# A change to a kernel

A Trainium2 kernel in raw Bass. Each change is traced through the code before it is run; then its result is given, and at the end why.

## The inputs

From the reference program:

~~~python
kernel_name = 'mk_conv_preact_d2_conv_nhwc128_r4_1607e8'
~~~

The reference program's inputs, by name, type and shape:

~~~text
x: float32 [1, 96, 96, 32]
L0_conv_mask: float32 [1, 96, 96]
L0_conv_ln_gamma: float32 [32]
L0_conv_ln_beta: float32 [32]
L0_conv_w_bias: float32 [4, 32]
L0_conv_wq: float32 [4, 32, 32]
L0_conv_wk: float32 [4, 32, 32]
L0_conv_wv: float32 [4, 32, 32]
L0_conv_wg: float32 [4, 32, 32]
L0_conv_bg: float32 [4, 32]
L0_conv_wo: float32 [32, 128]
L0_conv_bo: float32 [32]
L1_conv_mask: float32 [1, 96, 96]
L1_conv_ln_in_w: float32 [32]
L1_conv_ln_in_b: float32 [32]
L1_conv_a_g_w: float32 [32, 32]
L1_conv_a_g_b: float32 [32]
L1_conv_a_p_w: float32 [32, 32]
L1_conv_a_p_b: float32 [32]
L1_conv_b_g_w: float32 [32, 32]
L1_conv_b_g_b: float32 [32]
L1_conv_b_p_w: float32 [32, 32]
L1_conv_b_p_b: float32 [32]
L1_conv_g_w: float32 [32, 32]
L1_conv_g_b: float32 [32]
L1_conv_ln_out_w: float32 [32]
L1_conv_ln_out_b: float32 [32]
L1_conv_z_w: float32 [32, 32]
L1_conv_z_b: float32 [32]
~~~

## The kernel

This version passes the check below. Parts that the changes do not touch are left out, as marked.

~~~python
from contextlib import ExitStack
import concourse.bass as bass
from concourse import mybir
N = 96
C = 32
H = 4
HD = H * C
COPIES = 4
P = 128
TOKENS = N * N
GROUP = 4
BLOCKS = N // GROUP
GN = GROUP * N
# ... lines 14 to 20 stand in the diff
BANK = 512
QUADS = BLOCKS // 4
TRIO = 3
SETS = BLOCKS // TRIO
MASKED = 3
TRI_BANKS = C // GROUP
FIRST_STACK = 4
# ... lines 28 to 31 left out
def triangle_kernel(nc, x, mask0, gamma0, beta0, w_bias, wq, wk, wv, wg, bg, wo, bo,
# ... lines 33 to 40 left out
    with ctx:
        def sb(name, shape, dt=f32):
            return ctx.enter_context(nc.sbuf_tensor(name, shape, dt))
        def sem(name):
            return ctx.enter_context(nc.semaphore(name))
        maps = sb("maps", [N, 3, BLOCKS, GROUP, C])
        xt = maps[:, 0]
        res = sb("res", [N, BLOCKS, GROUP, C])
        work = maps[:, 1]
        square = maps[:, 2]
        gate_sb = sb("gate_sb", [N, BLOCKS, GROUP, C])
        x_stack = sb("x_stack", [P, GROUP, BLOCKS, N], f32r)
        ident = sb("ident", [P, P])
# ... lines 54 to 84 left out
        wv_st = sb("wv_st", [P, HD], f32r)
        wg_st = sb("wg_st", [P, HD], f32r)
# ... lines 87 to 90 left out
        wo_t = sb("wo_t", [HD, C])
        tri_z = sb("tri_z", [P, GROUP, C])
        tri_b = sb("tri_b", [P, PW + C], f32r)
        rows_hi = sb("rows_hi", [2, PW + C], f32r)
        lo_row = sb("lo_row", [2, 1])
        ones_r = sb("ones_r", [P, N], f32r)
# ... lines 97 to 103 stand in the diff
        bias_lo = sb("bias_lo", [P, 2, GROUP, H, N], f32r)
# ... lines 105 to 113 stand in the diff
        SHARED = max(3 * BLOCKS * N, 2 * C * N + BLOCKS * N)
        shared = sb("shared", [P, SHARED])
        x_t = shared[:, 0:BLOCKS * N].rearrange("p (b j) -> p b j", j=N)
        raw_t = x_t
        centered_t = shared[:, BLOCKS * N:2 * BLOCKS * N].rearrange("p (b j) -> p b j", j=N)
        squares_t = shared[:, 2 * BLOCKS * N:3 * BLOCKS * N].rearrange("p (b j) -> p b j", j=N)
        x_parts = shared[:, BLOCKS * N:3 * BLOCKS * N].rearrange("p (t b j) -> p t b j", t=2, j=N)
        ab = shared[0:N, 0:2 * C * N].rearrange("k (i t h) -> k i t h", t=2, h=C)
        zn_t = shared[:, 2 * C * N:2 * C * N + BLOCKS * N].rearrange("p (b j) -> p b j", j=N)
        tn_t = zn_t
        def by_blocks(v):
            return v.rearrange("j b f c -> j (b f c)").rearrange("j (b c f) -> j b c f", c=C, f=GROUP)
        def by_layer(v, layer):
            return v.rearrange("j b f c -> j b c f") if layer else by_blocks(v)
# ... lines 128 to 136 stand in the diff
        wg_wide = w_fourfold[:, (H + 1) * HD:(H + 2) * HD]
        free = g_sb.rearrange("p s f n -> p (s f n)")
        z_const = free[0:N, 0:HD]
        z_centering = free[:, HD:2 * HD]
# ... lines 141 to 163 stand in the diff
        weights_loaded = sem("weights_loaded")
        weights2_loaded = sem("weights2_loaded")
        ident_zeroed = sem("ident_zeroed")
        ident_made = sem("ident_made")
# ... lines 168 to 181 left out
        biased = sem("biased")
# ... lines 183 to 218 left out
        stacked_more = sem("stacked_more")
        bias_mm = sem("bias_mm")
        bias_copied = sem("bias_copied")
        bias_spread = sem("bias_spread")
        bias_ready = sem("bias_ready")
        bias_copy = sem("bias_copy")
        u_done = sem("u_done")
# ... lines 226 to 233 stand in the diff
        max_ready = sem("max_ready")
        exp_done = sem("exp_done")
        rden_ready = sem("rden_ready")
        probs_ready = sem("probs_ready")
        t_done = sem("t_done")
        t_ready = sem("t_ready")
        pv_done = sem("pv_done")
        o_ready = sem("o_ready")
        y_done = sem("y_done")
        y_added = sem("y_added")
# ... lines 244 to 255 left out
            return v.rearrange("(o c) -> o c", o=1)
        def need(eng, s, value):
            if value > 0:
                eng.wait_ge(s, value)
# ... lines 260 to 280 stand in the diff
            return (q + 4 * layer) % 8
        Z_AFTER = 5
# ... lines 283 to 289 stand in the diff
            return banks[GROUP * (n % 2) + f]
        def projections(n, at):
            first = GROUP * (n % 2)
            outs = psum[0:N, first * BANK:(first + GROUP) * BANK].rearrange("p (f x) -> p f x", f=GROUP)[:, :, 0:TRIO * PW]
            return outs.rearrange("p f (b c) -> p f b c", b=TRIO)[:, :, :, at]
        def trio(n):
            return slice(TRIO * n, TRIO * n + TRIO)
        def z_bank(q):
            return banks[4 + q] if q < 4 else banks[q - 2]
        def store(eng, f, quads):
            at = slice(4 * quads[0], 4 * quads[-1] + 4)
            eng.dma_start(out[0, f * BLOCKS:(f + 1) * BLOCKS][at].rearrange("b j c -> j b c"),
                          square[:, at, f, :]).then_inc(stored, 16)
        inverse = tok[:, 3].rearrange("j b f -> j (b f)").rearrange("j (f b) -> j b f", f=GROUP)
        def scale_gates(eng, q):
            at = slice(4 * q, 4 * q + 4)
            return eng.tensor_tensor(gate_sb[:, at], gate_sb[:, at], inverse[:, at].unsqueeze(3).to_broadcast([N, 4, GROUP, C]),
                                     ALU.mult)
        def add_residual(eng, q):
            at = slice(4 * q, 4 * q + 4)
# ... lines 310 to 312 left out
        def _(sp):
            for f in range(GROUP):
                sp.dma_start(xt[:, :, f, :],
                             x[0, f * BLOCKS:(f + 1) * BLOCKS].rearrange("b j c -> j b c")).then_inc(x_loaded[f], 16)
            for n, v in enumerate(norm_rows):
                sp.dma_start(norm_in[n:n + 1, :], row(v)).then_inc(weights_loaded, 16)
            sp.dma_start(mask1_in[:, :], mask1[0]).then_inc(weights2_loaded, 16)
            sp.dma_start(tri_in2[:, :], b_p_w).then_inc(weights2_loaded, 16)
            sp.dma_start(wz_in[:, :], z_w).then_inc(weights2_loaded, 16)
            for n, w in enumerate(tri_weights):
                sp.dma_start(tri_in[n * C:(n + 1) * C, :], w).then_inc(weights2_loaded, 16)
            for n, v in enumerate(tri_biases):
                sp.dma_start(rows_in[:, n * C:(n + 1) * C], row(v).to_broadcast([2, C])).then_inc(weights2_loaded, 16)
            def stack(at, blocks, done):
                for k in range(COPIES):
                    sp.dma_start(x_stack[k:P:COPIES, :, at:at + blocks, :].bitcast(f32).rearrange("c f b j -> c f (b j)"),
                                 x_parts[:, k % 2, at:at + blocks, :].rearrange("p b j -> p (b j)")).then_inc(done, 16)
            sp.wait_ge(mask_split, 3)
            for t in range(2):
                sp.dma_start(mask_flat[t * GROUP:(t + 1) * GROUP], mask_parts[:, t]).then_inc(mask_spread, 16)
            sp.wait_ge(parts_ready, FIRST_STACK // 4)
# ... lines 334 to 340 stand in the diff
                    sp.wait_ge(split_done, g + 1)
# ... lines 342 to 365 stand in the diff
                else:
                    sp.wait_ge(out_more, POOL_QUADS)
                for f in range(GROUP // 2):
                    store(sp, f, quads)
            sp.wait_ge(stored, 16 * len(PIECES) * GROUP)
        @block.gpsimd
        def _(pool):
            pool.memset(ident[:, :], 0.0).then_inc(ident_zeroed, 1)
            pool.wait_ge(ident_zeroed, 1)
            pool.affine_select(out=ident[:, :], in_=ident[:, :], compare_op=ALU.not_equal, fill=1.0,
                               base=0, pattern=[[-1, P]], channel_multiplier=1).then_inc(ident_made, 1)
            pool.wait_ge(mask_loaded, 16)
            pool.tensor_scalar(mask_v[:, :], mask_in[:, :], -1.0, INF, ALU.add, ALU.mult).then_inc(mask_split, 1)
            pool.wait_ge(mask_split, 1)
            pool.tensor_copy(mask_parts[:, 0].bitcast(f32r), mask_v[:, :]).then_inc(mask_split, 1)
            pool.wait_ge(mask_split, 2)
# ... lines 382 to 388 stand in the diff
                pool.wait_ge(zeroed, n + 1)
            pool.wait_ge(weights_loaded, WEIGHT_DMAS)
            for to, w in ((wk_wide, wk_in.rearrange("d h c -> d (h c)")), (wv_wide, wv_in[:, :]), (wg_wide, wg_in[:, :])):
                rows, columns = w.shape
                pool.tensor_copy(to.rearrange("p (c k) -> p c k", k=COPIES),
                                 w.unsqueeze(2).to_broadcast([rows, columns, COPIES])).then_inc(copied_fourfold, 1)
            for f in range(GROUP):
                pool.wait_ge(x_loaded[f], 16)
            for n in range(CHUNKS):
# ... lines 398 to 411 stand in the diff
                pool.wait_ge(gates_ready, 2 * n + 2)
                constant = z_const.rearrange("j (f c) -> j f c", f=GROUP)[:, None, :, :].to_broadcast([N, TRIO, GROUP, C])
                pool.tensor_tensor(product, gate_sb[:, trio(n)], constant, ALU.mult).then_inc(const_gated, 1)
                pool.wait_ge(const_gated, 2 * n + 1)
                pool.tensor_tensor(res[:, trio(n)], res[:, trio(n)], product, ALU.add).then_inc(const_gated, 1)
                pool.wait_ge(const_gated, 2 * n + 2)
            def add_squares():
                for n in range(1, TRI_BANKS - 1):
                    pool.wait_ge(tri_squared, n + 1)
                    need(pool, squares_added, n - 1)
                    pool.tensor_tensor(square_parts, squares[:, 0] if n == 1 else square_parts, squares[:, n],
                                       ALU.add).then_inc(squares_added, 1)
# ... lines 424 to 433 left out
        def _(act):
# ... lines 435 to 442 left out
            act.dma_start(bo_row[:, :], row(bo).to_broadcast([N, C])).then_inc(weights_loaded, 16)
            def raw_copy(q, layer):
                act.wait_ge(raw_transposed, QUADS * layer + q + 1)
                act.activation(raw_t[:, 4 * q:4 * q + 4].rearrange("p b j -> p (b j)"),
                               banks[raw_bank(q, layer)][:, 0:GN], ACT.Copy,
                               accum_out=stat[:, q:q + 1]).then_inc(raw_copied, 1)
            def load_table(n, function):
                act.activation(table[:, n:n + 1], ident[0:1, 0:1], function)
            def norm_front(layer):
# ... lines 452 to 456 left out
                act.activation(squares_t, raw_t, ACT.Square, bias=stat[:, QUADS + 1:QUADS + 2],
                               accum_out=stat[:, QUADS + 2:QUADS + 3]).then_inc(chan_squared, 1)
# ... lines 459 to 463 left out
                for q in range(QUADS):
                    act.wait_ge(d_done, QUADS * layer + q + 1)
                    act.activation(work[:, 4 * q:4 * q + 4].rearrange("j b f c -> j (b f c)"),
                                   banks[q][0:N, :], ACT.Square).then_inc(d_squared, 1)
                    if not layer and q < GROUP:
                        second_diagonals(q)
                if layer:
                    act.wait_ge(z_prep_mm, 1)
                    act.activation(z_centered, bank_w[:, 0:HD], ACT.Copy)
                    act.activation(z_const, bank_w[0:N, HD:2 * HD], ACT.Copy).then_inc(z_prep_copied, 1)
                act.wait_ge(var_ready, 2 * layer + 2)
                act.activation(tok[:, 2], tok[:, 1], ACT.Sqrt).then_inc(root_ready, 1)
            def first_weights():
                act.wait_ge(weights_loaded, WEIGHT_DMAS)
                act.activation(wq_in[:, :, :], wq_in[:, :, :], ACT.Copy, scale=float(C) ** -0.5).then_inc(wq_scaled, 1)
                act.activation(w_wide[0:H], wb_in[:, :].unsqueeze(2).to_broadcast([H, C, GROUP]), ACT.Copy)
                act.activation(norm_wide[:, :, :], norm_in[:, :].unsqueeze(2).to_broadcast([6, C, GROUP]),
                               ACT.Copy).then_inc(widened, 1)
            def first_copies():
                act.wait_ge(prep_mm, 1)
                act.activation(w_all[:, :], bank_w[:, 0:W_ALL], ACT.Copy).then_inc(prep_copied, 1)
                act.wait_ge(weights2_loaded, WEIGHT2_DMAS)
                act.activation(w_wide2, wz_in[:, :].unsqueeze(2).to_broadcast([C, C, GROUP]),
                               ACT.Copy).then_inc(widened, 1)
            def second_diagonals(f):
# ... lines 489 to 491 left out
                if f == GROUP - 1:
                    act.activation(mask1_t[:, :], bank_w[0:N, C:C + N], ACT.Copy).then_inc(prep2_copied, 1)
# ... lines 494 to 496 left out
            load_table(1, ACT.Exp)
            act.wait_ge(tri_stack_mm, 1)
            act.wait_ge(stacks_made, 3)
            act.activation(w_all[:, 0:PW + 2], bank_w[:, 0:PW + 2], ACT.Copy).then_inc(tri_stack_copied, 1)
            act.wait_ge(consts_made, CONSTS)
            act.wait_ge(prep_copied, 1)
            for f in range(GROUP):
                act.activation(wb_diag[:, :, f], w_all[:, 3 * HD:3 * HD + H], ACT.Copy, scale=members[:, f:f + 1])
            act.activation(gb[:, :], w_all[:, 3 * HD + H:3 * HD + H + 6], ACT.Copy).then_inc(scales_ready, 1)
            act.wait_ge(scales_ready, 1)
            for b in range(QUADS + BIAS_AFTER):
                if b < QUADS:
                    act.wait_ge(transposed, b + 1)
                    act.activation(x_t[:, 4 * b:4 * b + 4, :].rearrange("p b j -> p (b j)"), banks[6 + b % 2][:, 0:GN],
                                   ACT.Identity, scale=gb[:, 0:1], bias=gb[:, 1:2]).then_inc(x_t_ready, 1)
                if b >= BIAS_AFTER:
                    q = b - BIAS_AFTER
# ... lines 514 to 553 stand in the diff
            def zn_copy(q):
                act.wait_ge(transposed, QUADS + q + 1)
                act.activation(zn_t[:, 4 * q:4 * q + 4, :].rearrange("p b j -> p (b j)"), banks[6 + q % 2][:, 0:GN],
                               ACT.Identity, scale=w_all[:, PW:PW + 1], bias=w_all[:, PW + 1:PW + 2]).then_inc(zn_ready, 1)
            for q in range(QUADS):
                zn_copy(q)
            for n in range(SETS):
                act.wait_ge(values_masked, n + 1)
                need(act, ab_ready, n - 1)
                act.activation(gates_ab[:, n % 2], projections(n, slice(0, VALUES * C)), ACT.Sigmoid).then_inc(gates_ready, 1)
                act.activation(gate_sb[:, trio(n)].rearrange("j b f c -> j f b c"),
                               projections(n, slice(VALUES * C, GATES * C)), ACT.Sigmoid).then_inc(gates_ready, 1)
            load_table(4, ACT.Sqrt)
            for b in range(TRI_BANKS):
                act.wait_ge(deviated, b + 1)
                act.activation(squares[:, b], deviations[:, b], ACT.Square).then_inc(tri_squared, 1)
                act.activation(tri_t[:, :, b * GROUP:(b + 1) * GROUP, :].rearrange("p b h f -> p h f b"),
                               banks[4 + b % 4][0:N, 0:GN].rearrange("p (h f b) -> p h f b", h=GROUP, f=GROUP),
                               ACT.Copy).then_inc(tri_copied, 1)
            for q in range(QUADS):
                act.wait_ge(block_t, q + 1)
                act.activation(tn_t[:, 4 * q:4 * q + 4, :].rearrange("p b j -> p (b j)"), banks[q % 4][:, 0:GN],
                               ACT.Copy).then_inc(tn_ready, 1)
# ... lines 577 to 593 left out
        def _(dve):
# ... lines 595 to 606 left out
            dve.tensor_reduce(members[:, :], ident[:, :].rearrange("p (c f) -> p f c", f=GROUP), AX.X,
                              ALU.add).then_inc(consts_made, 1)
# ... lines 609 to 620 left out
            def norm_front(src, layer):
# ... lines 622 to 644 left out
                for q in range(QUADS):
                    at = slice(4 * q, 4 * q + 4)
# ... lines 647 to 651 left out
                for q in range(QUADS):
                    at = slice(4 * q, 4 * q + 4)
# ... lines 654 to 667 left out
            def z_preparation():
# ... lines 669 to 672 left out
                dve.tensor_copy(beta_wide, gb[:, 5:6].to_broadcast([P, N])).then_inc(z_prepared, 1)
# ... lines 674 to 684 left out
            def gate_z(q):
                at = slice(4 * q, 4 * q + 4)
# ... lines 687 to 692 left out
            def tri_statistics():
                for n in range(TRI_BANKS):
                    dve.wait_ge(tri_done, n + 1)
                    scores = banks[4 + n % 4][0:N, 0:GN].rearrange("j (h i) -> j h i", h=GROUP)
                    if n == 0:
                        link(dve.tensor_copy(pivot, scores[:, 0]))
                    dve.tensor_tensor(deviations[:, n], scores, pivot[:, None, :].to_broadcast([N, GROUP, N]),
                                      ALU.subtract).then_inc(deviated, 1)
# ... lines 701 to 708 left out
                link(dve.tensor_tensor(square_parts, square_parts, squares[:, TRI_BANKS - 1], ALU.add))
                link(dve.tensor_reduce(square_total, square_parts.rearrange("j h i -> j i h"), AX.X, ALU.add))
                link(dve.tensor_tensor(square_total, square_total, mean_square, ALU.add))
                dve.tensor_scalar(tok[:, 1].rearrange("j b f -> j (b f)"), square_total, 1.0 / C, EPS,
                                  ALU.mult, ALU.add).then_inc(var_ready, 1)
                gate_z(0).then_inc(z_gated, 1)
                dve.wait_ge(root_ready, 5)
                dve.reciprocal(tok[:, 3], tok[:, 2]).then_inc(root_inverted, 1)
                dve.wait_ge(root_inverted, 1)
            norm_front(xt, 0)
            for b in range(QUADS):
                at = slice(4 * b, 4 * b + 4)
                dve.wait_ge(x_t_ready, b + 1)
                link(dve.tensor_copy(x_parts[:, 0, at, :].bitcast(f32r), x_t[:, at, :]))
                dve.tensor_tensor(x_parts[:, 1, at, :].bitcast(f32r), x_t[:, at, :], x_parts[:, 0, at, :],
                                  ALU.subtract).then_inc(parts_ready, 1)
# ... lines 725 to 736 stand in the diff
            dve.tensor_tensor(bias_lo[0:N, 0, 0], pair_bias[:, :, :], bias_hi[0:N].bitcast(f32),
                              ALU.subtract).then_inc(bias_ready, 1)
# ... lines 739 to 787 stand in the diff
            mask_rows = mask1_t[:, :].rearrange("p (f b) -> p f b", f=GROUP)
            def mask_values(n):
                dve.wait_ge(proj_done, n + 1)
                need(dve, ab_ready, n + 1 - MASKED)
                dve.tensor_tensor(masked[n % MASKED], projections(n, slice(GATES * C, PW)),
                                  mask_rows[:, :, trio(n)].unsqueeze(3).to_broadcast([N, GROUP, TRIO, VALUES * C]),
                                  ALU.mult).then_inc(values_masked, 1)
            mask_values(0)
            for n in range(SETS):
# ... lines 797 to 800 left out
                dve.tensor_tensor(ab.rearrange("k (f b) t h -> k f b (t h)", f=GROUP)[:, :, trio(n)],
                                  masked[n % MASKED], gates_ab[:, n % 2], ALU.mult).then_inc(ab_ready, 1)
# ... lines 803 to 812 left out
        def _(pe):
# ... lines 814 to 816 left out
            def to_groups(at, w, moving):
                for f in range(GROUP):
                    mm = pe.matmul(bank_w[f * C:(f + 1) * C, at], w, moving, start=True, stop=True)
# ... lines 820 to 822 left out
            def raw_transposes(src, q, layer):
                for n in range(4):
                    mm = pe.transpose(banks[raw_bank(q, layer)][:, n * N:(n + 1) * N],
                                      src[:, 4 * q + n].rearrange("j f c -> j (f c)"), ident[0:N, 0:N])
                mm.then_inc(raw_transposed, 1)
            def norm_front(src, layer):
# ... lines 829 to 841 left out
                for q in range(QUADS):
                    for n in range(4):
                        mm = pe.matmul(banks[q][0:N, n * HD:(n + 1) * HD], centered_t[:, 4 * q + n, :],
# ... lines 845 to 853 left out
            def block_transposes(q, layer, read):
# ... lines 855 to 858 left out
                for n in range(4):
                    src = (square[:, 4 * q + n].rearrange("p f c -> p (f c)") if layer else
                           by_blocks(square)[:, 4 * q + n].rearrange("p c f -> p (c f)"))
                    mm = pe.transpose(banks[6 + q % 2][:, n * N:(n + 1) * N], src, ident[0:N, 0:N])
                mm.then_inc(transposed, 1)
            def first_weights():
# ... lines 865 to 874 left out
                pe.transpose(bank_w[:, 3 * HD + H + 6:W_ALL], wo_in[:, :], ident[0:C, 0:C]).then_inc(prep_mm, 1)
            def second_weights():
# ... lines 877 to 879 left out
                pe.transpose(bank_w[0:N, C:C + N], mask1_in[:, :], ident[0:N, 0:N]).then_inc(prep2_mm, 1)
# ... lines 881 to 885 left out
            to_groups(slice(0, HD), tri_in[:, :], ident[:, :])
            to_groups(slice(HD, PW), tri_in2[:, :], ident[0:C, 0:C])
            to_groups(slice(PW, PW + 2), norm_in[:, :], ident[0:6, 2:4]).then_inc(tri_stack_mm, 1)
            pe.wait_ge(tri_stack_copied, 1)
            for b in range(QUADS + BIAS_AFTER - 1):
# ... lines 891 to 893 left out
                if q >= 0:
# ... lines 895 to 897 left out
                    pe.matmul(banks[q][0:GROUP * H, 0:GN], wb_diag[:, :, :].rearrange("p h f -> p (h f)"),
                              x_t[:, 4 * q:4 * q + 4, :].rearrange("p b j -> p (b j)"),
                              start=True, stop=True).then_inc(bias_mm, 1)
# ... lines 901 to 976 stand in the diff
            pe.wait_ge(stacked_first, 16 * COPIES)
# ... lines 978 to 989 stand in the diff
                need(pe, gates_ready, 2 * (n - 1))
                for f in range(GROUP):
                    pe.matmul(projection_bank(n, f)[0:N, 0:TRIO * PW], ones_r[:, :],
                              tri_b[:, None, 0:PW].to_broadcast([P, TRIO, PW]), start=True, stop=False)
                for b in range(TRIO):
                    for f in range(GROUP):
                        at = slice(f * C, (f + 1) * C)
                        mm = pe.matmul(projection_bank(n, f)[0:N, b * PW:(b + 1) * PW], zn_t[at, TRIO * n + b, :],
                                       w_all[at, 0:PW], start=False, stop=b == TRIO - 1)
                mm.then_inc(proj_done, 1)
# ... lines 1000 to 1008 left out
            for b in range(TRI_BANKS):
                need(pe, tri_copied, b - 3)
                for n in range(GROUP):
                    h = b * GROUP + n
                    mm = pe.matmul(banks[4 + b % 4][0:N, n * N:(n + 1) * N], ab[:, :, 1, h], ab[:, :, 0, h],
                                   start=True, stop=True)
                mm.then_inc(tri_done, 1)
            pe.wait_ge(tri_copied, TRI_BANKS)
            for q in range(QUADS + Z_AFTER):
                if q < QUADS:
                    need(pe, tn_ready, q - 3)
                    for n in range(4):
                        mm = pe.transpose(banks[q % 4][:, n * N:(n + 1) * N],
                                          tri_t[:, 4 * q + n].rearrange("p c f -> p (c f)"), ident[0:N, 0:N])
                    mm.then_inc(block_t, 1)
                z = q - Z_AFTER
                if z >= 0:
                    pe.wait_ge(tn_ready, z + 1)
                    for n in range(4):
                        mm = pe.matmul(z_bank(z)[0:N, n * HD:(n + 1) * HD], tn_t[:, 4 * z + n, :], z_centered,
                                       start=True, stop=True)
                    mm.then_inc(z_done, 1)
# ... lines 1031 to 1050 left out
~~~

## The check

Each version is built for the chip and then run in the instruction-level simulator with its race detector on. The run must end, and the outputs must be finite and agree with the reference within bounds. A version can fail by a data race, a semaphore race, a deadlock, NaN or inf, wrong values, a read of memory that it has not written, or a refusal by the build. The simulator fills memory that was never written with NaN and refuses most reads of bytes that still belong to an earlier tile. The race detector takes semaphore waits and drains, with what follows from them, as order. Queue order serves between TensorE's matmuls and transposes, except in the row-tile case below; on another engine it does not order a compute instruction's write after an earlier compute instruction's read, whatever the distance. It also counts as data races, when nothing orders them, two engines on one PSUM bank and 32-partition quadrant, reads included; two matmuls from different row tiles of one tiling mode into one bank and quadrant; and two Pool instructions in which different Q7 cores both read or both write the same 16 partitions, the cores being counted from each operand's start partition. A wait on an engine's compute instruction covers its earlier compute instructions. Most reads of SBUF or PSUM bytes last written under another tensor's name are refused, padding included.

## Change 1, to the kernel above

~~~diff
--- before.py
+++ after.py
@@ -14,7 +14,9 @@
 CHUNKS = 4
 CB = BLOCKS // CHUNKS
 BODY = 8
-SLOTS = 4
+PAIRS = N // 2
+SLOTS = 3
+U_SLOTS = 3
 GATES = 3
 VALUES = 2
 PW = (GATES + VALUES) * C
@@ -97,7 +99,8 @@
         stat = sb("stat", [P, QUADS + 6])
         tok = sb("tok", [N, 4, BLOCKS, GROUP])
         masked_more = sb("masked_more", [N, H * HD * 3 // 2])
-        u_split = sb("u_split", [P, 2, 2, GN], f32r)
+        u_split = sb("u_split", [P, U_SLOTS, 2, GN], f32r)
+        u_full = sb("u_full", [P, GN])
         u_st = sb("u_st", [P, 2, H, GROUP, N], f32r)
         pair_bias = sb("pair_bias", [N, H, N])
         bias_hi = sb("bias_hi", [P, H, N], f32r)
@@ -105,9 +108,7 @@
         neg_max = sb("neg_max", [N, BODY, H])
         den = sb("den", [N, BODY, H])
         rden = sb("rden", [N, BODY, H])
-        probs = sb("probs", [N, SLOTS, H, N])
-        probs_t = sb("probs_t", [P, 2, H, N])
-        v_sb = sb("v_sb", [P, 2, GROUP, HD])
+        turned = sb("turned", [P, 2, 2, BANK])
         g_sb = sb("g_sb", [HD, 2, GROUP, N])
         o_sb = sb("o_sb", [HD, 2, GROUP, N])
         w_wide2 = g_sb.rearrange("p s f n -> p (s f n)")[0:C, 0:C * GROUP].rearrange("p (c f) -> p c f", f=GROUP)
@@ -128,9 +129,11 @@
         tri_t = by_blocks(xt)
         deviations, squares = (v.rearrange("j b f c -> j (b f c)").rearrange("j (n h i) -> j n h i", n=TRI_BANKS, h=GROUP)
                                for v in (work, square))
-        sum_parts, square_parts = probs[:, 0], probs[:, 1]
-        pivot = probs[:, 2, 0]
-        moments = probs[:, 3]
+        probs = work.rearrange("j b f c -> j (b f c)")[:, 0:SLOTS * 2 * H * N].rearrange(
+            "j (s r h k) -> j s r h k", s=SLOTS, r=2, h=H)
+        spare = turned[0:N].rearrange("j s r x -> j (s r x)")
+        sum_parts, square_parts, moments = (spare[:, t * GN:(t + 1) * GN].rearrange("j (h i) -> j h i", h=H) for t in range(3))
+        pivot = spare[:, 3 * GN:3 * GN + N]
         w_fourfold = o_sb.rearrange("p s f n -> p (s f n)")
         wk_wide = w_fourfold[0:C, 0:H * HD]
         wv_wide = w_fourfold[:, H * HD:(H + 1) * HD]
@@ -141,23 +144,23 @@
         z_scaled = free[:, 2 * HD:3 * HD]
         z_centered = free[:, 3 * HD:4 * HD]
         beta_wide = free[:, 4 * HD:4 * HD + N]
-        gate_const = v_sb[0:N].rearrange("j s i c -> j s (i c)").rearrange("j s (b f c) -> j s b f c", f=GROUP, c=C)
+        gate_const = u_split[0:N, 0:2].bitcast(f32).rearrange("j s t n -> j s (t n)")[:, :, 0:GROUP * HD].rearrange(
+            "j s (b f c) -> j s b f c", f=GROUP, c=C)
         mask_flat = gate_sb[C:C + 2 * GROUP].rearrange("p b f c -> p (b f c)")[:, 0:BLOCKS * N].rearrange(
             "p (b n) -> p b n", n=N)
         masked = [v.rearrange("j (f b c) -> j f b c", f=GROUP, b=TRIO)
-                  for v in (masked_more[:, :], probs_t[0:N].rearrange("j s h q -> j (s h q)"),
+                  for v in (masked_more[:, :], work.rearrange("j b f c -> j (b f c)")[:, 0:2 * GN],
                             o_sb[0:N].rearrange("j s f n -> j (s f n)"))]
-        gates_ab = probs.rearrange("j s h k -> j (s h k)").rearrange("j (s f b c) -> j s f b c", s=2, f=GROUP, b=TRIO)
+        gates_ab = spare[:, 0:4 * GN].rearrange("j (s f b c) -> j s f b c", s=2, f=GROUP, b=TRIO)
         bias_t = gate_sb[0:GROUP * H].rearrange("p b f c -> p (b f c)")[:, 0:BLOCKS * N].rearrange(
             "p (b j) -> p b j", j=N)
         psum = ctx.enter_context(nc.psum_tensor("psum", [P, 8 * BANK], f32))
         banks = [psum[:, n * BANK:(n + 1) * BANK] for n in range(8)]
         bank_ug = banks[0]
-        bank_v = banks[1]
+        bank_o = banks[1]
         bank_w = banks[7]
         bank_stat = banks[6]
-        bank_t = banks[2]
-        bank_o = banks[3]
+        bank_t = banks[2:4]
         bank_s = banks[4:8]
         x_loaded = [sem(f"x_loaded{f}") for f in range(GROUP)]
         mask_loaded = sem("mask_loaded")
@@ -226,8 +229,7 @@
         u_hi = sem("u_hi")
         u_lo = sem("u_lo")
         staged = [sem(f"staged{n}") for n in range(2)]
-        v_done = sem("v_done")
-        v_ready = sem("v_ready")
+        u_copied = sem("u_copied")
         g_done = sem("g_done")
         g_ready = sem("g_ready")
         scores_done = sem("scores_done")
@@ -260,21 +262,15 @@
         tri_weights = [a_g_w, b_g_w, g_w, a_p_w]
         tri_biases = [a_g_b, b_g_b, g_b, a_p_b, b_p_b, z_b]
         norm_rows = [gamma0, beta0, ln_in_w, ln_in_b, ln_out_w, ln_out_b]
-        S_AHEAD, T_BEHIND, PV_BEHIND = 2, 3, 4
-        U_AHEAD = 3
-        Y_AFTER = 2 * GROUP + 1
-        STEPS = N - GROUP + Y_AFTER + 2
-        def live(r, m):
-            return 0 <= BODY * r + m < N
-        def group(r, m):
-            return r * (BODY // GROUP) + m // GROUP
-        def par(m):
-            return (m // GROUP) % 2
-        def uses(r, m):
-            return r + m // BODY + 1
-        def run_steps(step):
-            for s in range(STEPS):
-                step(s // BODY, s % BODY)
+        T_BEHIND, PV_BEHIND = 2, 3
+        U_EARLY = 3
+        U_BEFORE = 5
+        O_AFTER, Y_AFTER = 4, 6
+        STEPS = 2 * (BLOCKS - 1) + Y_AFTER + 1
+        def live(k):
+            return 0 <= k < PAIRS
+        def uses(g):
+            return g // 2 + 1
         BIAS_AFTER = 3
         RAW_EARLY = 4
         def raw_bank(q, layer):
@@ -283,7 +279,7 @@
         W_ALL = 3 * HD + H + 6 + C
         CONSTS = 4
         STAGED = 5
-        ZEROED = 4
+        ZEROED = 3
         WEIGHT_DMAS = 16 * (8 + len(norm_rows))
         WEIGHT2_DMAS = 16 * (3 + len(tri_weights) + len(tri_biases))
         def projection_bank(n, f):
@@ -334,7 +330,8 @@
             stack(0, 1, stacked)
             stack(1, FIRST_STACK - 1, stacked_first)
             sp.wait_ge(zeroed, ZEROED)
-            def stage(g, p):
+            def stage(g):
+                p = g % 2
                 sp.dma_start(bias_lo[N:N + 2, p].bitcast(f32),
                              mask_flat[:, g:g + 1, :].to_broadcast([2 * GROUP, H, N])).then_inc(staged[p], 16)
                 for t, split_done in enumerate((u_hi, u_lo)):
@@ -342,24 +339,21 @@
                     for k in (2 * t, 2 * t + 1):
                         sp.dma_start(
                             u_st[k:P:COPIES, p].bitcast(f32).rearrange("c h f k -> c h (f k)"),
-                            u_split[:, p, t].bitcast(f32)).then_inc(staged[p], 16)
-            def step_sp(r, m):
-                if m % GROUP or not live(r, m + GROUP):
-                    return
-                g = group(r, m) + 1
-                need(sp, scores_done, GROUP * (g - 1))
-                stage(g, par(m + GROUP))
-                if m == 0 and live(r, BODY + GROUP * (FIRST_STACK - 2)):
-                    need(sp, stacked_more, 16 * COPIES * r)
-                    stack(2 * r + FIRST_STACK, 2, stacked_more)
+                            u_split[:, g % U_SLOTS, t].bitcast(f32)).then_inc(staged[p], 16)
             sp.wait_ge(stacked, 16 * COPIES)
             sp.wait_ge(mask_spread, 32)
-            stage(0, 0)
+            stage(0)
             sp.wait_ge(bias_copied, QUADS)
             for h in range(H):
                 sp.dma_start(pair_bias[:, h, :], bias_t[h * GROUP:(h + 1) * GROUP]).then_inc(bias_spread, 16)
             sp.wait_ge(parts_ready, QUADS)
-            run_steps(step_sp)
+            for g in range(1, BLOCKS):
+                need(sp, scores_done, GROUP * (g - 1))
+                stage(g)
+                at = g - 1 + FIRST_STACK
+                if g % 2 and at < BLOCKS:
+                    need(sp, stacked_more, 16 * COPIES * (g // 2))
+                    stack(at, 2, stacked_more)
             for n, quads in enumerate(PIECES):
                 if quads[0]:
                     sp.wait_ge(out_ready, quads[-1] + 1 - POOL_QUADS)
@@ -382,7 +376,7 @@
             pool.tensor_tensor(mask_parts[:, 1].bitcast(f32r), mask_v[:, :], mask_parts[:, 0],
                                ALU.subtract).then_inc(mask_split, 1)
             pool.wait_ge(ident_made, 1)
-            zeros = (probs_t[N:P, :, :, :], v_sb[N:P, :, :, :], bias_hi[N:P, :, :].bitcast(f32),
+            zeros = (turned[N:P, :, :, :], bias_hi[N:P, :, :].bitcast(f32),
                      bias_lo[N:P, :, :, :, :].bitcast(f32))
             for n, at in enumerate(zeros):
                 pool.memset(at, 0.0).then_inc(zeroed, 1)
@@ -398,14 +392,23 @@
                 rows = slice(n * CB, (n + 1) * CB)
                 pool.tensor_tensor(res[:, rows], xt[:, rows], bo_row[:, None, None, :].to_broadcast([N, CB, GROUP, C]),
                                    ALU.add).then_inc(biased, 1)
-            def normalise(r, m):
-                if not live(r, m):
-                    return
-                pool.wait_ge(rden_ready, BODY * r + m + 1)
-                pool.tensor_tensor(probs[:, m % SLOTS], probs[:, m % SLOTS],
-                                   rden[:, m, :].unsqueeze(2).to_broadcast([N, H, N]),
-                                   ALU.mult).then_inc(probs_ready, 1)
-            run_steps(normalise)
+            def step_pool(k):
+                if live(k - 1):
+                    at = probs[:, (k - 1) % SLOTS]
+                    rows = slice(2 * (k - 1) % BODY, 2 * (k - 1) % BODY + 2)
+                    pool.wait_ge(rden_ready, k)
+                    pool.tensor_tensor(at, at, rden[:, rows, :].unsqueeze(3).to_broadcast([N, 2, H, N]),
+                                       ALU.mult).then_inc(probs_ready, 1)
+                g = (k + U_BEFORE) // 2
+                if k % 2 and U_EARLY <= g < BLOCKS:
+                    pool.wait_ge(u_copied, g - U_EARLY + 1)
+                    pool.wait_ge(staged[(g - U_SLOTS) % 2], 16 * STAGED * uses(g - U_SLOTS))
+                    pool.tensor_copy(u_split[:, g % U_SLOTS, 0], u_full[:, :]).then_inc(u_hi, 1)
+                    pool.wait_ge(u_hi, g + 1)
+                    pool.tensor_tensor(u_split[:, g % U_SLOTS, 1], u_full[:, :], u_split[:, g % U_SLOTS, 0].bitcast(f32),
+                                       ALU.subtract).then_inc(u_lo, 1)
+            for k in range(STEPS):
+                step_pool(k)
             pool.wait_ge(z_prep_copied, 1)
             for n in range(SETS):
                 product = gate_const[:, n % 2, 0:TRIO]
@@ -514,40 +517,38 @@
                     act.wait_ge(bias_mm, q + 1)
                     act.activation(bias_t[:, 4 * q:4 * q + 4, :].rearrange("p b j -> p (b j)"),
                                    banks[q][0:GROUP * H, 0:GN], ACT.Copy).then_inc(bias_copied, 1)
-            def high_part(g, p):
+            def high_part(g):
                 act.wait_ge(u_done, g + 1)
-                act.activation(u_split[:, p, 0], bank_ug[:, 0:GN], ACT.Copy).then_inc(u_hi, 1)
-            def step_act(r, m):
-                if not live(r, m):
-                    if BODY * r + m - N < RAW_EARLY:
-                        raw_copy(BODY * r + m - N, 1)
-                    return
-                s = BODY * r + m
-                act.wait_ge(max_ready, s + 1)
-                need(act, t_done, s + 1 - SLOTS)
-                for h in range(H):
-                    e = act.activation(probs[:, m % SLOTS, h], bank_s[m % 4][0:N, h * N:(h + 1) * N],
-                                       ACT.Exp, bias=neg_max[:, m, h:h + 1], accum_out=den[:, m, h:h + 1])
-                e.then_inc(exp_done, 1)
-                if m % GROUP == 3 and live(r, m + U_AHEAD * GROUP):
-                    act.wait_ge(staged[par(m + GROUP)], 16 * STAGED * uses(r, m + GROUP))
-                    high_part(group(r, m) + U_AHEAD, par(m + GROUP))
-                if m % GROUP == 1:
-                    gate_of(group(r, m), par(m))
+                act.activation(u_split[:, g, 0], bank_ug[:, 0:GN], ACT.Copy).then_inc(u_hi, 1)
+            def step_act(k):
+                if live(k):
+                    act.wait_ge(max_ready, k + 1)
+                    need(act, t_done, k + 1 - SLOTS)
+                    for n in range(2):
+                        r = 2 * k + n
+                        for h in range(H):
+                            e = act.activation(probs[:, k % SLOTS, n, h], bank_s[r % 4][0:N, h * N:(h + 1) * N], ACT.Exp,
+                                               bias=neg_max[:, r % BODY, h:h + 1], accum_out=den[:, r % BODY, h:h + 1])
+                        e.then_inc(exp_done, 1)
+                if k % 2 == 0 and 0 <= k // 2 - 1 < BLOCKS:
+                    gate_of(k // 2 - 1, (k // 2 - 1) % 2)
+                for q in (2 * (k - PAIRS), 2 * (k - PAIRS) + 1):
+                    if 0 <= q < RAW_EARLY:
+                        raw_copy(q, 1)
             def gate_of(g, p):
                 act.wait_ge(g_done, g + 1)
                 act.activation(g_sb[:, p].rearrange("p i q -> p (i q)"), bank_ug[:, 0:GN], ACT.Tanh,
                                scale=0.5, bias=bg_half[:, 0:1]).then_inc(g_ready, 1)
-            high_part(0, 0)
+            high_part(0)
             act.activation(bg_half[:, :], bg_col[:, :], ACT.Copy, scale=0.5)
             act.activation(wo_t[:, :], w_all[:, 3 * HD + H + 6:W_ALL], ACT.Copy, scale=0.5)
-            high_part(1, 1)
+            high_part(1)
             act.wait_ge(bias_ready, 1)
             act.activation(bias_lo[0:N, 1], bias_lo[0:N, 0, 0:1].bitcast(f32).to_broadcast([N, GROUP, H, N]),
                            ACT.Copy).then_inc(bias_copy, 1)
-            act.wait_ge(staged[0], 16 * STAGED)
-            high_part(2, 0)
-            run_steps(step_act)
+            high_part(2)
+            for k in range(STEPS):
+                step_act(k)
             load_table(2, ACT.Sqrt)
             norm_front(1)
             load_table(3, ACT.Sigmoid)
@@ -725,12 +726,12 @@
             dve.wait_ge(weights2_loaded, WEIGHT2_DMAS)
             link(dve.tensor_copy(rows_hi[:, :], rows_in[:, :]))
             split(tri_b[0:2, :], rows_hi[:, :], rows_in[:, :], lo_row[:, 0:1]).then_inc(rows_split, 1)
-            def low_part(g, p):
+            def low_part(g):
                 dve.wait_ge(u_hi, g + 1)
-                dve.tensor_tensor(u_split[:, p, 1], bank_ug[:, 0:GN], u_split[:, p, 0].bitcast(f32),
+                dve.tensor_tensor(u_split[:, g, 1], bank_ug[:, 0:GN], u_split[:, g, 0].bitcast(f32),
                                   ALU.subtract).then_inc(u_lo, 1)
-            low_part(0, 0)
-            low_part(1, 1)
+            low_part(0)
+            low_part(1)
             dve.wait_ge(bias_spread, 16 * H)
             dve.wait_ge(zeroed, ZEROED)
             link(dve.tensor_copy(bias_hi[0:N], pair_bias[:, :, :]))
@@ -739,49 +740,48 @@
             dve.wait_ge(bias_ready, 1)
             dve.tensor_copy(bias_lo[0:N, 0, 1:GROUP],
                             bias_lo[0:N, 0, 0:1].bitcast(f32).to_broadcast([N, GROUP - 1, H, N])).then_inc(bias_ready, 1)
-            def minus_max(r, m):
-                dve.wait_ge(scores_done, BODY * r + m + 1)
-                dve.tensor_reduce(neg_max[:, m % BODY, :],
-                                  bank_s[m % 4][0:N, 0:H * N].rearrange("p (h k) -> p h k", h=H),
+            def rows_of(k):
+                return slice(2 * k % BODY, 2 * k % BODY + 2)
+            def minus_max(k):
+                first = 4 + 2 * k % 4
+                scores = psum[0:N, first * BANK:(first + 2) * BANK].rearrange("p (r x) -> p r x", r=2)[:, :, 0:H * N]
+                dve.wait_ge(scores_done, 2 * k + 2)
+                dve.tensor_reduce(neg_max[:, rows_of(k), :], scores.rearrange("p r (h k) -> p r h k", h=H),
                                   AX.X, ALU.max, negate=True).then_inc(max_ready, 1)
-            def step_dve(r, m):
-                s = BODY * r + m
-                n = m % GROUP
-                if live(r, m + 1):
-                    minus_max(r, m + 1)
-                if n == 0 and live(r, m + 2 * GROUP):
-                    low_part(group(r, m) + 2, par(m))
-                if n == 1 and live(r, m):
-                    g = group(r, m)
-                    dve.wait_ge(v_done, g + 1)
-                    need(dve, pv_done, GROUP * g - GROUP)
-                    dve.tensor_copy(v_sb[0:N, par(m)].rearrange("p i c -> p (i c)"),
-                                    bank_v[0:N, :]).then_inc(v_ready, 1)
-                if n == 2 and live(r, m - 1 - Y_AFTER):
-                    g = group(r, m - 1 - Y_AFTER)
-                    dve.wait_ge(y_done, g + 1)
-                    dve.wait_ge(g_ready, min(g + 3, BLOCKS))
+            def step_dve(k):
+                if live(k + 1):
+                    minus_max(k + 1)
+                if live(k - 1):
+                    dve.wait_ge(exp_done, 2 * k)
+                    dve.reciprocal(rden[:, rows_of(k - 1), :], den[:, rows_of(k - 1), :]).then_inc(rden_ready, 1)
+                j = k - T_BEHIND
+                if live(j):
+                    dve.wait_ge(t_done, j + 1)
+                    need(dve, pv_done, j - 1)
+                    dve.tensor_copy(turned[0:N, j % 2].rearrange("p r x -> p (r x)"),
+                                    psum[0:N, 2 * BANK:4 * BANK]).then_inc(t_ready, 1)
+                g = (k + U_BEFORE) // 2
+                if k % 2 and U_EARLY <= g < BLOCKS:
+                    dve.wait_ge(u_done, g + 1)
+                    dve.wait_ge(u_lo, g)
+                    dve.tensor_copy(u_full[:, :], bank_ug[:, 0:GN]).then_inc(u_copied, 1)
+                y, g = (k - Y_AFTER) // 2, (k - O_AFTER) // 2
+                if k % 2 == 0 and 0 <= y < BLOCKS:
+                    dve.wait_ge(y_done, y + 1)
+                if k % 2 == 0 and 0 <= g < BLOCKS:
+                    dve.wait_ge(pv_done, 2 * g + 2)
+                    dve.wait_ge(g_ready, g + 1)
+                    dve.scalar_tensor_tensor(o_sb[:, g % 2].rearrange("p i q -> p (i q)"),
+                                             g_sb[:, g % 2].rearrange("p i q -> p (i q)"), 1.0, bank_o[:, 0:GN],
+                                             ALU.add, ALU.mult).then_inc(o_ready, 1)
+                if k % 2 == 0 and 0 <= y < BLOCKS:
                     dve.wait_ge(biased, CHUNKS)
-                    rows = res[:, g:g + 1].rearrange("p b f c -> p (b f c)")
-                    dve.tensor_tensor(rows, bank_ug[0:N, GN:BANK], rows, ALU.add).then_inc(y_added, 1)
-                if live(r, m - T_BEHIND):
-                    dve.wait_ge(t_done, s - T_BEHIND + 1)
-                    need(dve, pv_done, s - T_BEHIND - 1)
-                    dve.tensor_copy(probs_t[0:N, (m - T_BEHIND) % 2].rearrange("p h q -> p (h q)"),
-                                    bank_t[0:N, 0:H * N]).then_inc(t_ready, 1)
-                if live(r, m - 1):
-                    dve.wait_ge(exp_done, s)
-                    at = (m - 1) % BODY
-                    dve.reciprocal(rden[:, at, :], den[:, at, :]).then_inc(rden_ready, 1)
-                if n == 3 and live(r, m - GROUP):
-                    g, p = group(r, m - GROUP), par(m - GROUP)
-                    dve.wait_ge(pv_done, GROUP * g + GROUP)
-                    dve.wait_ge(g_ready, g + 1)
-                    dve.scalar_tensor_tensor(o_sb[:, p].rearrange("p i q -> p (i q)"),
-                                             g_sb[:, p].rearrange("p i q -> p (i q)"), 1.0, bank_o[:, 0:GN],
-                                             ALU.add, ALU.mult).then_inc(o_ready, 1)
-            minus_max(0, 0)
-            run_steps(step_dve)
+                    rows = res[:, y:y + 1].rearrange("p b f c -> p (b f c)")
+                    dve.tensor_tensor(rows, bank_o[0:N, GN:BANK], rows, ALU.add).then_inc(y_added, 1)
+            low_part(2)
+            minus_max(0)
+            for k in range(STEPS):
+                step_dve(k)
             dve.wait_ge(y_added, BLOCKS)
             norm_front(res, 1)
             dve.wait_ge(prep2_copied, 1)
@@ -901,76 +901,72 @@
             def x_block(g):
                 return x_stack[:, :, g:g + 1, :].rearrange("p f b j -> p f (b j)")
             def u_projection(g):
-                need(pe, u_lo, g)
-                need(pe, g_ready, g - 2)
+                need(pe, u_lo, min(g, U_EARLY))
+                need(pe, u_copied, g - U_EARLY)
+                need(pe, g_ready, g - U_EARLY)
                 pe.matmul(bank_ug[:, 0:GN], wa_st[:, :], x_block(g), start=True, stop=True).then_inc(u_done, 1)
-            def scores_of(r, m):
-                g, p, i = group(r, m), par(m), m % GROUP
+            def scores_of(r):
+                g, i = r // GROUP, r % GROUP
+                p = g % 2
                 if i == 0:
-                    pe.wait_ge(staged[p], 16 * STAGED * uses(r, m))
-                need(pe, exp_done, BODY * r + m - 3)
-                scores = bank_s[m % 4][0:N, 0:H * N]
+                    pe.wait_ge(staged[p], 16 * STAGED * uses(g))
+                need(pe, exp_done, r - 3)
+                scores = bank_s[r % 4][0:N, 0:H * N]
                 pe.matmul(scores, x_stack[:, i, g, :], u_st[:, p, :, i, :], start=True, stop=False)
                 pe.matmul(scores, ident_r[:, :], bias_hi[:, :, :].rearrange("p h k -> p (h k)"),
                           start=False, stop=False)
                 pe.matmul(scores, ident_r[:, :], bias_lo[:, p, i].rearrange("p h k -> p (h k)"),
                           start=False, stop=True).then_inc(scores_done, 1)
-            def step_pe(r, m):
-                s = BODY * r + m
-                n = m % GROUP
-                if live(r, m + S_AHEAD):
-                    scores_of(r, m + S_AHEAD)
-                if N <= s < N + RAW_EARLY:
-                    pe.wait_ge(exp_done, s - 3)
-                    pe.wait_ge(y_added, 4 * (s - N) + 4)
-                    raw_transposes(res, s - N, 1)
-                if n == 0 and live(r, m):
-                    g, p = group(r, m), par(m)
-                    need(pe, v_ready, g)
+            def step_pe(k):
+                for r in (2 * k + 2, 2 * k + 3):
+                    if r < N:
+                        scores_of(r)
+                    elif r < N + RAW_EARLY:
+                        pe.wait_ge(exp_done, r - 3)
+                        pe.wait_ge(y_added, 4 * (r - N) + 4)
+                        raw_transposes(res, r - N, 1)
+                g = (k + U_BEFORE) // 2
+                if k % 2 and U_EARLY <= g < BLOCKS:
+                    if g >= FIRST_STACK:
+                        pe.wait_ge(stacked_more, 16 * COPIES * ((g - FIRST_STACK) // 2 + 1))
+                    u_projection(g)
+                g = k // 2 - 1
+                if k % 2 == 0 and 0 <= g < BLOCKS:
+                    need(pe, u_copied, min(g + 1, BLOCKS - U_EARLY))
+                    need(pe, g_ready, g)
+                    pe.matmul(bank_ug[:, 0:GN], wg_st[:, :], x_block(g), start=True, stop=True).then_inc(g_done, 1)
+                j = k - T_BEHIND
+                if live(j):
+                    need(pe, t_ready, j)
+                    for n in range(2):
+                        g, i = (2 * j + n) // GROUP, (2 * j + n) % GROUP
+                        pe.matmul(bank_t[n][0:N, GN:BANK], x_stack[:, i, g, :], wv_st[:, :], start=True, stop=True)
+                    pe.wait_ge(probs_ready, j + 1)
+                    for n in range(2):
+                        for h in range(H):
+                            mm = pe.transpose(bank_t[n][0:N, h * N:(h + 1) * N], probs[:, j % SLOTS, n, h, :], ident[0:N, 0:N])
+                    mm.then_inc(t_done, 1)
+                j = k - PV_BEHIND
+                if live(j):
+                    pe.wait_ge(t_ready, j + 1)
+                    if j % 2 == 0:
+                        need(pe, o_ready, j // 2)
+                        need(pe, y_added, j // 2 - 1)
+                    for n in range(2):
+                        i = (2 * j + n) % GROUP
+                        for h in range(H):
+                            mm = pe.matmul(bank_o[h * C:(h + 1) * C, i * N:(i + 1) * N],
+                                           turned[:, j % 2, n, GN + h * C:GN + (h + 1) * C],
+                                           turned[:, j % 2, n, h * N:(h + 1) * N], start=True, stop=True)
+                    mm.then_inc(pv_done, 1)
+                y = (k - Y_AFTER) // 2
+                if k % 2 == 0 and 0 <= y < BLOCKS:
+                    pe.wait_ge(o_ready, y + 1)
+                    need(pe, y_added, y)
                     for i in range(GROUP):
-                        mm = pe.matmul(bank_v[0:N, i * HD:(i + 1) * HD], x_stack[:, i, g, :], wv_st[:, :],
-                                       start=True, stop=True)
-                    mm.then_inc(v_done, 1)
-                if n == 1 and live(r, m - Y_AFTER):
-                    g, p = group(r, m - Y_AFTER), par(m - Y_AFTER)
-                    pe.wait_ge(o_ready, g + 1)
-                    pe.wait_ge(u_lo, min(g + 5, BLOCKS))
-                    pe.wait_ge(g_ready, min(g + 2, BLOCKS))
-                    need(pe, y_added, g)
-                    for i in range(GROUP):
-                        mm = pe.matmul(bank_ug[0:N, GN + i * C:GN + (i + 1) * C], o_sb[:, p, i, :], wo_t[:, :],
+                        mm = pe.matmul(bank_o[0:N, GN + i * C:GN + (i + 1) * C], o_sb[:, y % 2, i, :], wo_t[:, :],
                                        start=True, stop=True)
                     mm.then_inc(y_done, 1)
-                if n == 1 and live(r, m):
-                    g = group(r, m)
-                    pe.wait_ge(u_lo, min(g + 3, BLOCKS))
-                    need(pe, g_ready, g)
-                    pe.matmul(bank_ug[:, 0:GN], wg_st[:, :], x_block(g), start=True, stop=True).then_inc(g_done, 1)
-                if n == 3 and live(r, m + U_AHEAD * GROUP):
-                    if m > GROUP:
-                        pe.wait_ge(stacked_more, 16 * COPIES * (r + 1))
-                    if live(r, m - 2 - Y_AFTER):
-                        pe.wait_ge(y_added, group(r, m - 2 - Y_AFTER) + 1)
-                    u_projection(group(r, m) + U_AHEAD)
-                if live(r, m - T_BEHIND):
-                    pe.wait_ge(probs_ready, s - T_BEHIND + 1)
-                    need(pe, t_ready, s - T_BEHIND)
-                    for h in range(H):
-                        mm = pe.transpose(bank_t[0:N, h * N:(h + 1) * N], probs[:, (m - T_BEHIND) % SLOTS, h, :],
-                                          ident[0:N, 0:N])
-                    mm.then_inc(t_done, 1)
-                if live(r, m - PV_BEHIND):
-                    j = m - PV_BEHIND
-                    g, p, i = group(r, j), par(j), j % GROUP
-                    pe.wait_ge(t_ready, s - PV_BEHIND + 1)
-                    if i == 0:
-                        pe.wait_ge(v_ready, g + 1)
-                        need(pe, o_ready, g)
-                    for h in range(H):
-                        mm = pe.matmul(bank_o[h * C:(h + 1) * C, i * N:(i + 1) * N],
-                                       v_sb[:, p, i, h * C:(h + 1) * C], probs_t[:, j % 2, h, :],
-                                       start=True, stop=True)
-                    mm.then_inc(pv_done, 1)
             pe.wait_ge(stacked, 16 * COPIES)
             pe.wait_ge(stacks_made, 3)
             u_projection(0)
@@ -978,12 +974,13 @@
             u_projection(1)
             pe.wait_ge(zeroed, ZEROED)
             pe.wait_ge(bias_ready, 1)
-            scores_of(0, 0)
+            scores_of(0)
             pe.wait_ge(bias_ready, 2)
-            scores_of(0, 1)
+            scores_of(1)
             u_projection(2)
             pe.wait_ge(bias_copy, 1)
-            run_steps(step_pe)
+            for k in range(STEPS):
+                step_pe(k)
             pe.wait_ge(y_added, BLOCKS)
             norm_front(res, 1)
             def project(n):
~~~

### Trace

1. The diff in order.
- Constants: PAIRS=48, SLOTS=3, U_SLOTS=3.
- `u_split` goes to 3 slots, `u_full` and `turned` are new, and `probs`, `probs_t`, `v_sb` go.
- `probs`, `masked[1]`, `gates_ab`, `sum_parts`, `square_parts`, `moments`, `pivot`, `gate_const` are new views.
- Banks: `bank_o`=1, `bank_t`=2 and 3.
- Semaphores: `u_copied` replaces `v_done`/`v_ready`.
- Schedule: STEPS=2*23+6+1=53, and ZEROED=3.
- SP loop over g; Pool normalises pairs and splits u for g>=3; ACT exps pairs; DVE and PE steps by pair.

2. Space and shapes. Removed: 6144+3072+4096=13312 bytes per partition. Added: 3072+1536+8192=12800. It shrinks. `probs` needs 3*2*4*96=2304 of `work`'s 3072. `gates_ab` takes 1536 of 2048, `pivot` ends at 1248, `masked[1]` is 768=4*3*64, and `gate_const` takes 512 of 768. All fit.

3. Increment counts. `exp_done` and `scores_done` rise per row. `max_ready`, `rden_ready`, `probs_ready`, `t_done`, `t_ready` and `pv_done` rise per pair, since their `then_inc` stands outside `for n`. The waits match: `exp_done, 2 * k` for pair k-1, and `pv_done, 2 * g + 2` for a group's two pairs.

4. Score banks. Is a bank rewritten under DVE or ACT? DVE reads banks 4-5 for even k, 6-7 for odd. Row r waits `exp_done` r-3, so row 4 waits for exp 0, which waits `max_ready` 1. Rows 2 and 3 have no exp wait and use banks 6 and 7. ACT's earlier reads of these precede `bias_copied`, then `bias_spread`, then `bias_ready`, which PE waits for. Closed.

5. The small tables. `minus_max(k+1)` overwrites `neg_max` of pair k-3; step k-1 already waited `exp_done` 2(k-1), pairs to k-2. `den` of pair k-4 is read before `minus_max(k)`, whose `max_ready` ACT awaits. `rden` of pair k-5 is used by Pool before the transposes counted by the `t_done` k-2 wait in DVE step k-1. Ordered.

6. `probs` ring. Exp k waits `t_done` k-2, thus pairs to k-3; k=3 needs 1, k=47 needs 45. Pool's in-place multiply precedes the transpose through `probs_ready`. First write into `work`: the earlier squares' consumer is DVE, and ACT waits `max_ready` 1, a later DVE instruction.

7. `bank_t` and `turned`. PE waits `t_ready` j before the v matmuls, so DVE has left both banks. The columns 0:384 (transposes) and 384:512 (v) fill both banks, so the 1024-column copy reads nothing unwritten. Every matmul there is a single start/stop group, so cleared written-bits cannot hurt. DVE rewrites slot j%2 after `pv_done` j-1, pairs to j-2. Rows 96:128 of `turned` are zeroed by Pool, and PE waits `zeroed` 3. The contraction over 128 rows is clean.

8. `bank_ug`. The order is u3 (k=1), gate0 (k=2), u4 (k=3), gate1 (k=4). u3 waits `u_lo` 3, after low_part(2). gate0 waits `u_copied` 1. u4 waits `u_copied` 1 and `g_ready` 1. Last u is 23 at k=41; gate20 at k=42 waits `u_copied` 21, which is u23; gate21 waits `g_ready` 21. PE never writes under a reader.

9. u splitting. For g=3 DVE copies after `u_done` 4 and `u_lo` 3; Pool then waits `u_copied` 1 and `staged[0]` 80. For g=5 it waits `staged[0]` 160=80*uses(2). For g=23 it waits for group 20, `staged[0]` 880. Can another stage's increments meet these? stage(2) needs `scores_done` 4, which needs `staged[0]` 80 complete, and each later use repeats that. `u_full` is rewritten only after `u_lo` g. ACT's and DVE's increments of `u_hi`/`u_lo` end at 3 before Pool's start, through `u_copied`. Pool's self-read of the high part has `u_hi` g+1 in front.

10. SP. stage(g) waits `scores_done` 4(g-1), freeing `u_st` and `bias_lo` of group g-2. Stacks at g=1,3,...,19 load blocks 4-5 through 22-23. PE asks 64 at g=4 and 5, 128 at g=6, 640 at g=23. Each stack waits for the former, so the counts are exact.

11. `bank_o`. At even k PE does pv of pair k-3, then y=(k-6)/2 after `o_ready` y+1. DVE waits `y_done` and `pv_done` before reading either part. PE's next write, at k+1, waits `o_ready` (k-2)/2 and `y_added` (k-4)/2, exactly DVE's two operations of step k. At k=4 there is no y, and `o_ready` 1 guards. At k=52, y=23 waits `o_ready` 24 and `y_added` 23. The bank collision which the Trainium skill describes per bank and quadrant (PSUM page) is kept off.

12. `g_sb` and `o_sb`. Gate g overwrites the tanh read by o of g-2. PE step 2g+1 waited `o_ready` g-1 before the gate matmul, also for g=21 where `u_copied` no longer helps. o of g follows `y_done` for g-1, freeing y of g-2.

13. Deadlock. PE step k needs exp of pairs to k-1, DVE's copies of k-1 or earlier and Pool's pair k-2. DVE step k needs PE step k's scores, transposes and y. Pool step k needs DVE step k's rden and copy. PE's y needs o from DVE step k-2. ACT pair k needs max from DVE step k-1 and `t_done` from PE step k-1 or earlier. No cycle. PE step 47 emits raw transposes 0 and 1 after `exp_done` 93 and 94, and ACT reads them at k=48 after gate23; 2 and 3 come one step later.

14. Tail views. ACT writes `gates_ab` in `turned` after the DVE/PE phase ends through `y_added` 24. Pool writes `gate_const` over u slots 0 and 1, whose DMAs ended before the scores. `masked[1]` in `work` is consumed by DVE before the tri matmuls, whose ab wait is not printed; `deviations` follow `tri_done`. Could norm leave a live value in `work`? The printed transposes take `square`; lines 622-667 are left out, so no fault can be shown.

15. Operands. Pool touches SBUF only (`u_full`, `probs`), DVE carries the PSUM read, and each has at most three free dims. Each DVE instruction has one PSUM input.

16. Weighing. No fault was met. The riskiest access is PE's pv write into `bank_o` while DVE reads both its parts, closed by `need(pe, o_ready, j // 2)` and `need(pe, y_added, j // 2 - 1)`. The forecast is a pass, with unprinted norm lines as the remaining doubt.

Verdict before the run: it passes the check (chance of passing: 86 in 100).

### Result

The version passed the check. It also gave the right result on a Trainium2 chip.

## Why change 1 passed

A near version failed with a data race:

~~~text
PsumBankConflict: PSUM bank conflict (core 0): PE WRITE(psum) and the earlier DVE READ(psum) both use PSUM bank 1, partitions 0-31, and nothing orders them: the earlier instruction is DVE instruction #270 and engine PE is only synchronized with DVE instructions through #269.
Prior Instruction I-2080 : DVE TensorTensor wait:S[biased]>=4 out=[dt.float32@res_set+2816:[[3072, 96], [1, 128]]] in=[dt.float32@psum_set+896:[[4096, 96], [1, 128]], dt.float32@res_set+2816:[[3072, 96], [1, 128]]] op=AluOpType.add  update:S[y_added]++1
[cut]
~~~

From that version to this one:

~~~diff
--- before.py
+++ after.py
@@ -963,4 +963,5 @@
                 if k % 2 == 0 and 0 <= y < BLOCKS:
                     pe.wait_ge(o_ready, y + 1)
+                    need(pe, y_added, y)
                     for i in range(GROUP):
                         mm = pe.matmul(bank_o[0:N, GN + i * C:GN + (i + 1) * C], o_sb[:, y % 2, i, :], wo_t[:, :],
~~~

The thinnest place is the output product's write into `bank_o`, whose columns GN onward DVE reads in the residual add. At an even step k, DVE issues the `scalar_tensor_tensor` that raises `o_ready`, then the add that raises `y_added`. Two steps later PE waits `o_ready` y+1, which covers only the first of the two; the add for y-1 comes right after it.

For y up to 22 another wait also covers the add: at PE step k-1, `need(pe, y_added, j // 2 - 1)` with j=k-4 asks for exactly y. At k=52, y=23, j would be 48, `live(j)` is false, and that wait is gone. Only `need(pe, y_added, y)`, asking for 23, remains.

The near version lacks that line, and its message fits. The earlier instruction reads `psum_set+896`, which is bank 1, column 384, and writes `res_set+2816`, which is 22*128: the add for y=22. PE is synchronised through #269, likely the `scalar_tensor_tensor`, and not #270. The message does not print the PE instruction; it is likely the y=23 product.

The deciding rule, one PSUM bank and quadrant for two engines only in order, comes from the message and from the Trainium skill's PSUM page. The simulator and the chip run both passed this version.

The trace in hindsight. The forecast was right. Step 11 decided it: it reached "At k=52, y=23 waits `o_ready` 24 and `y_added` 23", the wait the near version lacks, without noting that this is the one trip where the probability-value wait no longer helps. Step 16 therefore names only the `j // 2` waits as the closing lines.

Step 15 has false words: "Each DVE instruction has one PSUM input"; the reciprocal of `den` has none, so the true bound is at most one. The other numbers recount correctly.

Steps 6 and 14 rested partly on left-out norm and `ab` lines; the pass shows no fault there under the check.

To carry over. When two readers of one PSUM bank raise separate semaphores and the next writer's order rests partly on a neighbouring block's wait, run the drain steps by hand and check which waits remain once that block's `live` test turns false.
